# A change to a kernel

A Trainium2 kernel in Tile for eight cores. Each change is traced through the code before it is run; then its result is given, and at the end why.

## The inputs

From the reference program:

~~~python
kernel_name = 'mk_decoder_preln_d1_seqx_r4_ea51df'
~~~

The reference program's inputs, by name, type and shape, before any split over the cores:

~~~text
x: bfloat16 [4, 1024, 256]
ctx_1024: bfloat16 [4, 64, 256]
L0_attn_W_qkv: bfloat16 [256, 768]
L0_attn_b_qkv: bfloat16 [768]
L0_attn_W_out: bfloat16 [256, 256]
L0_attn_b_out: bfloat16 [256]
L0_xattn_Wq: bfloat16 [256, 256]
L0_xattn_bq: bfloat16 [256]
L0_xattn_Wk: bfloat16 [256, 256]
L0_xattn_bk: bfloat16 [256]
L0_xattn_Wv: bfloat16 [256, 256]
L0_xattn_bv: bfloat16 [256]
L0_xattn_Wo: bfloat16 [256, 256]
L0_xattn_bo: bfloat16 [256]
L0_ffn_W_fc: bfloat16 [1024, 256]
L0_ffn_ln_w: bfloat16 [1024]
L0_ffn_ln_b: bfloat16 [1024]
L0_ffn_W_proj: bfloat16 [256, 1024]
~~~

## The kernel

This version passes the check below.

~~~python
import numpy as np
import concourse.bass as bass
from concourse import mybir
F32 = mybir.dt.float32
BF16 = mybir.dt.bfloat16
ACTF = mybir.ActivationFunctionType
ALU = mybir.AluOpType
AXX = mybir.AxisListType.X
P = 128
E = 256
H = 16
D = 16
HID = 1024
LN_EPS = 1e-5
ALL8 = ("core_a", "core_b", "hbm")
def input_shard_spec():
    return {
        "x": (("core_a", "core_b"), "hbm", None),
        "ctx_1024": (("core_a", "core_b"), None, None),
        "L0_ffn_W_fc": (ALL8, None),
        "L0_ffn_W_proj": (None, ALL8),
        "L0_ffn_ln_w": (ALL8,),
        "L0_ffn_ln_b": (ALL8,),
    }
def peer(arm, src_rank, dst_rank):
    from concourse.libnrt import PhysicalAddress, get_dma_mask_from_physical, logical_to_physical_core_id
    base = arm.logical - arm.logical % 8
    src = logical_to_physical_core_id(base + src_rank, arm.node_id_4)
    dst = logical_to_physical_core_id(base + dst_rank, arm.node_id_4)
    pa = PhysicalAddress.from_phys(dst, node_id=arm.node_id_4)
    return pa.pnc, pa.rid, get_dma_mask_from_physical(src, dst)
def kernel(tc, ins, outs):
    from contextlib import ExitStack
    with ExitStack() as st:
        build(tc, ins, outs[0], st)
def build(tc, ins, out, st):
    nc = tc.nc
    V, A, T, G = nc.vector, nc.scalar, nc.tensor, nc.gpsimd
    cpool = st.enter_context(tc.tile_pool(name="const", bufs=1))
    wpool = st.enter_context(tc.tile_pool(name="work", bufs=2))
    ppool = st.enter_context(tc.tile_pool(name="probs", bufs=8))
    psS = st.enter_context(tc.tile_pool(name="psS", bufs=2, space=bass.MemoryType.PSUM))
    psO = st.enter_context(tc.tile_pool(name="psO", bufs=1, space=bass.MemoryType.PSUM))
    psM = st.enter_context(tc.tile_pool(name="psM", bufs=2, space=bass.MemoryType.PSUM))
    def misc(shape, dt=F32):
        return psM.tile(shape, dt, name="misc")
    def bigp(shape):
        return psS.tile(shape, F32, name="S")
    def const(shape, dt, name):
        return cpool.tile(shape, dt, name=name)
    A.preload_act_table_set("natural_log_exp_and_others")
    xv = ins["x"][0].rearrange("(p t) d -> p t d", t=4)
    xt = [const([P, n, E], BF16, f"xt{i}") for i, n in enumerate((1, 1, 2))]
    xs = [xt[0][:, 0, :], xt[1][:, 0, :], xt[2][:, 0, :], xt[2][:, 1, :]]
    hm = np.zeros((P, 140), np.float32)
    hm[:, :128] = np.eye(P)
    for p in range(P):
        hm[p, 128 + p // 16] = 1.0
        hm[p, 136 + p // 16 % 4] = 1.0
    import ml_dtypes
    cst_d = nc.inline_tensor(hm.astype(ml_dtypes.bfloat16), name="cst_d")
    cst = const([P, 140], BF16, "cst")
    ident = cst[:, 0:128]
    wq = ins["L0_attn_W_qkv"][:, :].rearrange("(k p) n -> p k n", p=P)
    wqkv = [const([P, 2, E], BF16, f"wqkv{i}") for i in range(3)]
    borow = const([1, E], BF16, "borow")
    nc.sync.dma_start(out=xt[0][:], in_=xv[:, 0:1, :])
    A.dma_start(out=wqkv[0][:], in_=wq[:, :, 0:256])
    nc.sync.dma_start(out=cst[:], in_=cst_d[:, :])
    bqc = const([P, 2], BF16, "bqc")
    A.dma_start(out=bqc[:], in_=ins["L0_attn_b_qkv"][0:256].rearrange("(c p) -> p c", p=P))
    nc.sync.dma_start(out=xt[1][:], in_=xv[:, 1:2, :])
    A.dma_start(out=wqkv[1][:], in_=wq[:, :, 256:512])
    nc.sync.dma_start(out=xt[2][:], in_=xv[:, 2:4, :])
    nc.sync.dma_start(out=wqkv[2][:], in_=wq[:, :, 512:768])
    epsc = const([P, 1], F32, "epsc")
    V.memset(epsc[:], LN_EPS)
    mhalf = const([P, 2], F32, "mhalf")
    ones_b = const([P, P], BF16, "ones_b")
    V.memset(ones_b[:], 1.0)
    ones_f = const([P, P], F32, "ones_f")
    scr = const([P, 512], BF16, "scr")
    V.memset(scr[:], 0.0)
    b2row = const([P, E], BF16, "b2row")
    bqf = const([P, 2], F32, "bqf")
    KV = [const([P, 2, 528], BF16, f"KV{g}") for g in range(4)]
    def Kap(t, c):
        return KV[t // 2][:, t % 2, c * P:(c + 1) * P]
    def Vap(t):
        return KV[t // 2][:, t % 2, 256:528].rearrange("p (h e) -> p h e", e=17)
    mask4 = const([P, 4, P], BF16, "mask4")
    mask8 = const([P, 8, P], BF16, "mask8")
    xnT = [const([P, 2, P], BF16, f"xnT{u}") for u in range(4)]
    Qm = [const([P, 2, 4, P], BF16, f"Qm{u}") for u in range(4)]
    QT = [const([P, 2, P], BF16, f"QT{u}") for u in range(4)]
    def rstd_pool(var, n, rs=None):
        if rs is None:
            rs = wpool.tile([P, n], F32, name="ln_rs")
        G.tensor_tensor(rs[:], var, mhalf[:, :n], ALU.pow)
        return rs
    def stats(t, mv):
        bs = wpool.tile([P, 6], F32, name="u_bs")
        V.bn_stats(bs[:], xs[t])
        V.bn_aggr(mv, bs[:])
    def rstd_act(mv, n):
        lg = wpool.tile([P, n], F32, name="u_lg")
        A.activation(lg[:], mv, ACTF.Ln, bias=epsc[:])
        rs = wpool.tile([P, n], F32, name="u_rs")
        A.activation(rs[:], lg[:], ACTF.Exp, scale=-0.5)
        return rs
    def unit_norm(t, mean, rs):
        xn = wpool.tile([P, E], BF16, name="u_xn")
        V.tensor_scalar(xn[:], xs[t], mean, rs, ALU.subtract, ALU.mult)
        return xn
    def unit_T(t, xn):
        tp = misc([P, 2, P], BF16)
        for k in range(2):
            T.transpose(tp[:, k, :], xn[:, k * P:(k + 1) * P], ident)
        V.tensor_copy(xnT[t][:], tp[:])
    def unit_q(t, q):
        for c in range(2):
            for k in range(2):
                T.matmul(q[:, c * P:(c + 1) * P], lhsT=wqkv[0][:, k, c * P:(c + 1) * P], rhs=xnT[t][:, k, :],
                         start=(k == 0), stop=(k == 1))
    def unit_k(t, kk):
        for c in range(2):
            for k in range(2):
                T.matmul(kk[:, c * P:(c + 1) * P], lhsT=wqkv[1][:, k, c * P:(c + 1) * P], rhs=xnT[t][:, k, :],
                         start=(k == 0), stop=(k == 1))
    def unit_v(t):
        v = misc([P, E])
        for k in range(2):
            T.matmul(v[:], lhsT=xnT[t][:, k, :], rhs=wqkv[2][:, k, :], start=(k == 0), stop=(k == 1))
        V.tensor_copy(Vap(t)[:, :, 0:16], v[:].rearrange("p (h d) -> p h d", d=16))
    def qmask(u, c):
        V.tensor_tensor(Qm[u][:, c], QT[u][:, c, :].unsqueeze(1).to_broadcast([P, 4, P]), mask4[:], ALU.mult)
    def load_w(name):
        t = const([P, 2, E], BF16, "w_" + name)
        nc.sync.dma_start(out=t[:], in_=ins[name][:, :].rearrange("(k p) n -> p k n", p=P))
        return t
    fcs = const([P, E], BF16, "fcs")
    nc.sync.dma_start(out=fcs[:], in_=ins["L0_ffn_W_fc"][:, :])
    pjs = const([P, 2, P], BF16, "pjs")
    nc.sync.dma_start(out=pjs[:], in_=ins["L0_ffn_W_proj"][:, :].rearrange("(k p) h -> p k h", p=P))
    wout = load_w("L0_attn_W_out")
    ctxt = const([64, E], BF16, "ctxt")
    nc.sync.dma_start(out=ctxt[:], in_=ins["ctx_1024"][0])
    wk2 = load_w("L0_xattn_Wk")
    wq2 = load_w("L0_xattn_Wq")
    wv2 = load_w("L0_xattn_Wv")
    wo2 = load_w("L0_xattn_Wo")
    cols = const([P, 6], BF16, "cols")
    lnwb = const([P, 2], BF16, "lnwb")
    G.dma_start(out=cols[:, 0:2], in_=ins["L0_attn_b_qkv"][512:768].rearrange("(c p) -> p c", p=P))
    boutb = const([P, E], BF16, "boutb")
    G.dma_start(out=boutb[:], in_=ins["L0_attn_b_out"][:].unsqueeze(0).to_broadcast([P, E]))
    G.dma_start(out=lnwb[:, 0:1], in_=ins["L0_ffn_ln_w"][:].unsqueeze(1))
    G.dma_start(out=lnwb[:, 1:2], in_=ins["L0_ffn_ln_b"][:].unsqueeze(1))
    def late_loads():
        G.dma_start(out=cols[:, 2:4], in_=ins["L0_xattn_bv"][:].rearrange("(c p) -> p c", p=P))
        G.dma_start(out=cols[:, 4:6], in_=ins["L0_xattn_bq"][:].rearrange("(c p) -> p c", p=P))
        G.dma_start(out=borow[:], in_=ins["L0_xattn_bo"][:].unsqueeze(0))
    W = {}
    def transpose_w(src, name):
        dst = const([P, 2, E], BF16, name)
        tp = misc([P, 2, E], BF16)
        for o in range(2):
            for k in range(2):
                T.transpose(tp[:, k, o * P:(o + 1) * P], src[:, o, k * P:(k + 1) * P], ident)
        V.tensor_copy(dst[:], tp[:])
        return dst
    def prep_x():
        lr = const([P, 2, P], BF16, "lr")
        sc = const([P, 2], F32, "bsc")
        V.tensor_scalar(sc[:], cols[:, 0:2], 1.0 / 16.0, None, ALU.mult)
        for k in range(2):
            V.tensor_scalar(lr[:, k, :], ones_b[:], sc[:, k:k + 1], None, ALU.mult)
        yield 0, .5, 2
        bp = misc([P, E])
        for k in range(2):
            T.matmul(bp[:], lhsT=lr[:, k, :], rhs=wout[:, k, :], start=(k == 0), stop=(k == 1))
        b1 = const([P, E], F32, "b1")
        V.tensor_tensor(b1[:], bp[:], boutb[:], ALU.add)
        W["b1"] = b1
        yield .26, .33, 1
        ctxT = const([P, 2, 2, 64], BF16, "ctxT")
        ctp = misc([P, 2, 64], BF16)
        for k in range(2):
            T.transpose(ctp[:, k, :], ctxt[:, k * P:(k + 1) * P], cst[0:64, 0:64])
        V.tensor_copy(ctxT[:], ctp[:].unsqueeze(2).to_broadcast([P, 2, 2, 64]))
        yield .25, .2, 1
        wkT = transpose_w(wk2, "wkT")
        yield .26, .33, 1
        K2m = const([P, 2, 8, 64], BF16, "K2m")
        k2 = misc([P, 2, 64])
        for c in range(2):
            for k in range(2):
                T.matmul(k2[:, c, :], lhsT=wkT[:, k, c * P:(c + 1) * P], rhs=ctxT[:, k, 0, :],
                         start=(k == 0), stop=(k == 1))
        k2s = const([P, 2, 64], BF16, "k2s")
        V.tensor_copy(k2s[:], k2[:])
        yield .16, .15, 1
        for c in range(2):
            V.tensor_tensor(K2m[:, c], k2s[:, c, :].unsqueeze(1).to_broadcast([P, 8, 64]),
                            mask8[:, :, 0:64], ALU.mult)
            yield 0, .34, 1
        W["wqT"] = transpose_w(wq2, "wqT")
        W["bq2"] = const([P, 2], F32, "bq2f")
        V.tensor_copy(W["bq2"][:], cols[:, 4:6])
        W["K2m"] = K2m
        yield .26, .4, 1
        wvT = transpose_w(wv2, "wvT")
        yield .26, .33, 1
        v2 = misc([P, E])
        for k in range(2):
            T.matmul(v2[:], lhsT=ctxT[:, k, :, :], rhs=wvT[:, k, :], start=(k == 0), stop=(k == 1))
        v2v = v2[:].rearrange("p (pr two d) -> p pr two d", two=2, d=16)
        for i in range(2):
            hs = slice(64 * i, 64 * i + 64)
            V.tensor_copy(V2x[hs, :, i, 0:16], v2v[hs, :, i, :])
        W["V2ok"] = 1
        yield .26, .4, 1
        W["woT"] = transpose_w(wo2, "woT")
        yield .26, .33, 1
        bp = misc([1, E])
        for k in range(2):
            T.matmul(bp[:], lhsT=cols[:, 2 + k:3 + k], rhs=W["woT"][:, k, :], start=(k == 0), stop=(k == 1))
        V.tensor_tensor(b2row[0:1, :], bp[:], borow[:], ALU.add)
        W["b2"] = b2row
        yield .35, .33, 1
    V2x = const([P, 8, 2, 17], BF16, "V2x")
    xb = const([P, 4, E], BF16, "xb")
    asum = const([P, 2], F32, "asum")
    gall = const([P, 8, 2], F32, "gall")
    wsh = const([P, 770], BF16, "wsh")
    wts = const([P, 8, 770], BF16, "wts")
    lnwf = const([P, 2], F32, "lnwf")
    def prep_pool():
        G.memset(V2x[:], 0.0)
        for i in range(2):
            G.memset(V2x[64 * i:64 * i + 64, :, i, 16:17], 1.0)
        G.memset(wsh[:, 512:513], 1.0)
        G.memset(wsh[:, 513:514], -1.0)
        G.tensor_copy(lnwf[:], lnwb[:])
        yield 0, 0, 1
        while "b1" not in W:
            yield 0, 0, 1
        for t in range(4):
            G.tensor_tensor(xb[:, t, :], xs[t], W["b1"][:], ALU.add)
            yield 0, 0, 1
        W["xb"] = 1
    def prep_f(cc):
        V.tensor_reduce(asum[:, 0:1], fcs[:], AXX, ALU.add, apply_absolute_value=True)
        V.tensor_reduce(asum[:, 1:2], pjs[:].rearrange("p a b -> p (a b)"), AXX, ALU.add, apply_absolute_value=True)
        cc.remote_dma_broadcast_einops(gall[:].rearrange("p r w -> p r w"), asum[:], remote_sem=cc.sems[2],
                                       repeat="R p f -> S p R f")
        cc.wait_inc(cc.sems[2], 16, acquire=[gall[:]])
        yield 0, .7, 14
        gsum = const([P, 2], F32, "gsum")
        V.tensor_reduce(gsum[:], gall[:].rearrange("p r w -> p w r"), AXX, ALU.add)
        yield 0, .1, 1
        gm = misc([P, 2])
        T.matmul(gm[:], lhsT=ones_f[:], rhs=gsum[:], start=True, stop=True)
        thr = const([P, 2, 2], F32, "thr")
        V.tensor_scalar(thr[:, :, 0], gm[:], 1.0 / (HID * E), 1e-6, ALU.mult, ALU.add)
        V.tensor_scalar(thr[:, :, 1], thr[:, :, 0], -0.5, None, ALU.mult)
        V.tensor_scalar(thr[:, :, 0], thr[:, :, 0], 0.5, None, ALU.mult)
        yield .1, .4, 1
        tern = []
        for wi, w in enumerate((fcs[:], pjs[:].rearrange("p a b -> p (a b)"))):
            ta = const([P, E], BF16, f"ta{wi}")
            tb = const([P, E], BF16, f"tb{wi}")
            V.tensor_scalar(ta[:], w, thr[:, wi, 1:2], 1.0, ALU.is_ge, ALU.subtract)
            V.tensor_scalar(tb[:], w, thr[:, wi, 0:1], None, ALU.is_gt)
            V.tensor_tensor(tb[:], tb[:], ta[:], ALU.add)
            tern.append(tb)
            yield 0, .6, 2
        tp = misc([P, 2, 2, P], BF16)
        for wi in range(2):
            for k in range(2):
                T.transpose(tp[:, wi, k, :], tern[wi][:, k * P:(k + 1) * P], ident)
        V.tensor_copy(wsh[:, 0:256], tp[:, 0])
        wp0 = const([P, E], BF16, "wp0")
        V.tensor_copy(wp0[:], tp[:, 1])
        yield .26, .4, 1
        G.tensor_scalar(wsh[:, 256:512], wp0[:], lnwf[:, 0:1], None, ALU.mult)
        G.tensor_scalar(wsh[:, 514:770], wp0[:], lnwf[:, 1:2], None, ALU.mult)
        cc.remote_dma_broadcast_einops(wts[:], wsh[:], remote_sem=cc.sems[3], repeat="R p f -> S p R f")
        cc.wait_inc(cc.sems[3], 16, acquire=[wts[:]])
        yield 0, 0, 9
        wsum = const([P, 4, 512], F32, "wsum")
        for t in range(4):
            for k, o in ((0, 256), (1, 514)):
                G.tensor_tensor(wsum[:, t, k * E:(k + 1) * E], wts[:, 2 * t, o:o + 256], wts[:, 2 * t + 1, o:o + 256],
                                ALU.add)
                yield 0, 0, 1
        for a, c in ((0, 1), (2, 3), (0, 2)):
            for k in range(2):
                ks = slice(k * E, (k + 1) * E)
                G.tensor_tensor(wsum[:, a, ks], wsum[:, a, ks], wsum[:, c, ks], ALU.add)
                yield 0, 0, 1
        W["wsum"] = wsum
        yield 0, 0, 1
        for k in range(2):
            col_sum(k)
            yield .5, .35, 2
        for b in range(2):
            add_c0(b)
            yield 0, 0, 1
    def col_sum(k):
        for nm in ("c0", "cs")[k:k + 1]:
            cs = misc([P, E])
            T.matmul(cs[:], lhsT=ones_f[:], rhs=W["wsum"][:, 0, (1 - k) * E:(2 - k) * E], start=True, stop=True)
            W[nm] = const([P, E], F32, nm + "f")
            V.tensor_copy(W[nm][:], cs[:])
    rall = const([P, 8, H], F32, "rall")
    cnt = const([P, 2], F32, "cnt")
    def normalise(O, idx=None):
        Ov = O[:, 0:272].rearrange("p (h e) -> p h e", e=17)
        if idx is None:
            r = wpool.tile([P, H], F32, name="rl")[:]
        else:
            r = rall[:, idx, :]
        V.reciprocal(r, Ov[:, :, 16])
        ao = wpool.tile([P, E], BF16, name="ao")
        V.tensor_tensor(ao[:].rearrange("p (h d) -> p h d", d=16), Ov[:, :, 0:16],
                        r.unsqueeze(2).to_broadcast([P, H, D]), ALU.mult)
        return ao
    def o_sum(b):
        o = wpool.tile([P, 272], F32, name="osum")
        V.tensor_copy(o[:], Ob[b][1][:, 0:272])
        yield
        V.tensor_tensor(o[:], o[:], Ob[b][0][:, 0:272], ALU.add)
        yield o
    def count_safe(j, idxs):
        n = len(idxs) * H
        r = rall[:, idxs[0]:idxs[-1] + 1, :].rearrange("p a h -> p (a h)")
        ok = wpool.tile([P, n], F32, name=f"ok{j}")
        V.tensor_scalar(ok[:], r, 1e-22, None, ALU.is_ge)
        ok2 = wpool.tile([P, n], F32, name=f"okb{j}")
        V.scalar_tensor_tensor(ok2[:], r, 1e22, ok[:], ALU.is_le, ALU.mult, accum_out=cnt[:, j:j + 1])
    def safe_count(cm, j):
        T.matmul(cm, lhsT=ones_f[:], rhs=cnt[:, j:j + 1], start=(j == 0), stop=(j == 1), skip_group_check=True)
        if j == 1:
            V.tensor_scalar(flag[:], cm[0:1, :], P * 8 * H - 0.5, None, ALU.is_gt)
    flag = const([1, 1], mybir.dt.int32, "flag")
    def safe_transpose(p):
        tp = misc([P, 8, P], BF16)
        for i in range(8):
            T.transpose(tp[:, i, :], p[:, i * P:(i + 1) * P], ident)
        pT = wpool.tile([P, 8, P], BF16, name="pT")
        V.tensor_copy(pT[:], tp[:])
        return pT
    def recompute():
        ds = bass.ds
        qall = const([P, 8, P], BF16, "qall")
        qw = const([P, 16, P], BF16, "qw")
        osb = const([P, 16, 17], F32, "osb")
        xall = const([P, 4, E], F32, "xall")
        gall2 = const([P, 4, 8 * P], BF16, "gall2")
        xcall = const([P, 4, E], F32, "xcall")
        yall = const([P, 4, E], BF16, "yall")
        for u in range(4):
            V.tensor_copy(qall[:, 2 * u:2 * u + 2, :], QT[u][:])
        with tc.For_i(0, 4) as b:
            for c in range(2):
                for g in range(2):
                    V.tensor_tensor(qw[:, c * 8 + g * 4:c * 8 + g * 4 + 4, :],
                                    qall[:, ds(b * 2 + c, 1), :].to_broadcast([P, 4, P]),
                                    mask8[:, g * 4:g * 4 + 4, :], ALU.mult)
            with tc.For_i(0, 16) as h:
                S = bigp([P, 8 * P])
                for kb in range(8):
                    T.matmul(S[:, kb * P:(kb + 1) * P], lhsT=qw[:, ds(h, 1), :].rearrange("p a q -> p (a q)"),
                             rhs=KV[kb // 2][:, kb % 2, ds((h // 8) * P, P)], start=True, stop=True)
                m = wpool.tile([P, 1], F32, name="rmax")
                V.tensor_reduce(m[:], S[:], AXX, ALU.max)
                V.tensor_scalar(m[:], m[:], -1.0, None, ALU.mult)
                p = wpool.tile([P, 8 * P], BF16, name="psafe")
                A.activation(p[:], S[:], ACTF.Exp, bias=m[:])
                pT = safe_transpose(p)
                o = misc([P, 17])
                for kb in range(8):
                    T.matmul(o[:], lhsT=pT[:, kb, :], rhs=KV[kb // 2][:, kb % 2, ds(h * 17 + 256, 17)],
                             start=(kb == 0), stop=(kb == 7))
                V.tensor_copy(osb[:, ds(h, 1), :].rearrange("p a e -> p (a e)"), o[:])
            aoT = transpose_act(normalise(osb[:].rearrange("p h e -> p (h e)")), "aoT", False)
            X = misc([P, E])
            T.matmul(X[:], lhsT=ident, rhs=xb[:, ds(b, 1), :].rearrange("p a e -> p (a e)"), start=True, stop=False,
                     skip_group_check=True)
            for k in range(2):
                T.matmul(X[:], lhsT=aoT[:, k, :], rhs=wout[:, k, :], start=False, stop=(k == 1), skip_group_check=True)
            mv, rs = ln_stats(X[:])
            q2T = x_q(transpose_act(ln_norm(X[:], mv, rs), "xn2T", False))
            S = bigp([P, 2, 512])
            for c in range(2):
                T.matmul(S[:, c, :], lhsT=q2T[:, c, :], rhs=W["K2m"][:, c].rearrange("p h m -> p (h m)"),
                         start=True, stop=True)
            Sv = S[:].rearrange("p c (h m) -> p (c h) m", m=64)
            m = wpool.tile([P, H], F32, name="xmax")
            V.tensor_reduce(m[:], Sv, AXX, ALU.max)
            sh = wpool.tile([P, H, 64], F32, name="xshift")
            V.tensor_tensor(sh[:], Sv, m[:].unsqueeze(2).to_broadcast([P, H, 64]), ALU.subtract)
            p = wpool.tile([P, 8 * P], BF16, name="psafe")
            A.activation(p[:], sh[:].rearrange("p h m -> p (h m)"), ACTF.Exp, scale=0.25)
            pT = safe_transpose(p)
            O2 = misc([P, 512])
            for pr in range(8):
                T.matmul(O2[:, pr * 34:(pr + 1) * 34], lhsT=pT[:, pr, :], rhs=V2x[:, pr, :, :],
                         start=(pr == 0), stop=True, skip_group_check=True)
            x_proj(X, transpose_act(normalise(O2), "ao2T", False))
            xv = xall[:, ds(b, 1), :].rearrange("p a e -> p (a e)")
            V.tensor_copy(xv, X[:])
            mv, rs = ln_stats(xv)
            xT = transpose_act(ln_norm(xv, mv, rs), "xn3s", False)
            xc = xcall[:, ds(b, 1), :].rearrange("p a e -> p (a e)")
            V.tensor_tensor(xc, xv, W["c0"][:], ALU.add)
            S = bigp([P, 8, P])
            for t in range(8):
                for k in range(2):
                    T.matmul(S[:, t, :], lhsT=wts[:, t, k * P:(k + 1) * P], rhs=xT[:, k, :],
                             start=(k == 0), stop=(k == 1))
            gs = wpool.tile([P, 8, P], BF16, name="gs")
            A.activation(gs[:].rearrange("p t q -> p (t q)"), S[:].rearrange("p t q -> p (t q)"), ACTF.Gelu)
            V.tensor_copy(gall2[:, ds(b, 1), :].rearrange("p a e -> p (a e)"), gs[:].rearrange("p t q -> p (t q)"))
            Gt["safe"] = gs
            y_stat("safe")
            y_main("safe")
            sm, rs = y_rs("safe")
            V.scalar_tensor_tensor(yall[:, ds(b, 1), :].rearrange("p a e -> p (a e)"), y_mid("safe", sm)[:], rs[:], xc,
                                   ALU.mult, ALU.add)
        for i in range(3):
            V.tensor_copy(Gt[i][:].rearrange("p t q -> p (t q)"), gall2[:, i, :])
            V.tensor_copy(x2c[i][:], xcall[:, i, :])
        V.tensor_copy(yout[0][:], yall[:, 0, :])
        return xall[:, 3, :]
    def evac(dst, src, tail):
        if tail:
            A.activation(dst, src, ACTF.Copy)
        else:
            V.tensor_copy(dst, src)
    def transpose_pe(src):
        tp = misc([P, 2, P], BF16)
        for k in range(2):
            T.transpose(tp[:, k, :], src[:, k * P:(k + 1) * P], ident)
        return tp
    def transpose_act(src, name, tail):
        tp = misc([P, 2, P], BF16)
        for k in range(2):
            T.transpose(tp[:, k, :], src[:, k * P:(k + 1) * P], ident)
        dst = wpool.tile([P, 2, P], BF16, name=name)
        evac(dst[:], tp[:], tail)
        return dst
    ln_n = [0]
    bs9 = [const([P, 9], F32, f"bs9_{i}") for i in range(2)]
    def ln_stats(src, mv=None, rs=None):
        bs = bs9[ln_n[0] % 2]
        ln_n[0] += 1
        if mv is None:
            mv = wpool.tile([P, 2], F32, name="c_mv")
        V.bn_stats(bs[:, 0:6], src)
        V.bn_aggr(mv[:], bs[:])
        return mv, rstd_pool(mv[:, 1:2], 1, rs)
    def ln_norm(src, mv, rs):
        xn = wpool.tile([P, E], BF16, name="c_xn")
        V.tensor_scalar(xn[:], src, mv[:, 0:1], rs[:], ALU.subtract, ALU.mult)
        return xn
    xn3T = [const([P, 2, P], BF16, f"xn3T{b}") for b in range(4)]
    x2c = [const([P, E], F32, f"x2c{b}") for b in range(4)]
    yout = [const([P, E], BF16, f"yout{b}") for b in range(4)]
    def chain(b):
        ao = normalise([*o_sum(b)][1], b)
        yield 0, 2.0, 1
        aoT = transpose_act(ao, "aoT", False)
        yield .13, .2, 1
        while "xb" not in W:
            yield 0, 0, 1
        pr = misc([P, E])
        for k in range(2):
            T.matmul(pr[:], lhsT=aoT[:, k, :], rhs=wout[:, k, :], start=(k == 0), stop=(k == 1))
        V.tensor_tensor(x2c[b][:], pr[:], xb[:, b, :], ALU.add)
        mv, rs = ln_stats(x2c[b][:])
        yield .26, .85, 2
        xn = ln_norm(x2c[b][:], mv, rs)
        yield 0, .45, 2 if b < 2 else 1
        xn2T = transpose_act(xn, "xn2T", False)
        yield .13, .2, 1
        while "K2m" not in W:
            yield 0, 0, 1
        q2T = x_q(xn2T)
        yield .26, .4, 1
        for hf in range(2):
            x_S(b, hf, q2T)
            if hf or b < 2:
                yield .26, 0, 1
        pts = [x_exp(b, hf) for hf in range(2)]
        yield -.4, 0, 1
        while "V2ok" not in W:
            yield 0, 0, 1
        for hf in range(2):
            x_PV(b, hf, pts[hf])
        yield .2, 0, 1
        ao2 = normalise(W["O2", b], 4 + b)
        yield 0, .6, 1
        ao2T = transpose_act(ao2, "ao2T", False)
        yield .13, .2, 1
        while "b2" not in W:
            yield 0, 0, 1
        pr = misc([P, E])
        T.matmul(pr[:], lhsT=ones_b[:], rhs=W["b2"][:], start=True, stop=False)
        for k in range(2):
            T.matmul(pr[:], lhsT=ao2T[:, k, :], rhs=W["woT"][:, k, :], start=False, stop=(k == 1))
        V.tensor_tensor(x2c[b][:], pr[:], x2c[b][:], ALU.add)
        mv, rs = ln_stats(x2c[b][:])
        yield .4, .85, 2 if b < 2 else 1
        xn3 = ln_norm(x2c[b][:], mv, rs)
        yield 0, .45, 2 if b < 2 else 1
        tp = misc([P, 2, P], BF16)
        for k in range(2):
            T.transpose(tp[:, k, :], xn3[:, k * P:(k + 1) * P], ident)
        V.tensor_copy(xn3T[b][:], tp[:])
        yield .13, .2, 1
    def x_proj(X, ao2T):
        T.matmul(X[:], lhsT=ones_b[:], rhs=W["b2"][:], start=False, stop=False, skip_group_check=True)
        for k in range(2):
            T.matmul(X[:], lhsT=ao2T[:, k, :], rhs=W["woT"][:, k, :], start=False, stop=(k == 1),
                     skip_group_check=True)
    def add_c0(b):
        G.tensor_tensor(x2c[b][:], x2c[b][:], W["c0"][:], ALU.add)
    def tail_chain(rest, osum3):
        b = 3
        ao = normalise(next(osum3), b)
        gelu(0)
        hidden(1, range(0, 3))
        aoT = transpose_act(ao, "aoT", False)
        X = psO.tile([P, 512], F32, name="O0")[:, 0:E]
        T.matmul(X[:], lhsT=ident, rhs=xb[:, b, :], start=True, stop=False, skip_group_check=True)
        hidden(1, range(3, 5))
        for k in range(2):
            T.matmul(X[:], lhsT=aoT[:, k, :], rhs=wout[:, k, :], start=False, stop=(k == 1), skip_group_check=True)
        mv, rs = ln_stats(X[:])
        hidden(1, range(5, 8))
        rest(1)
        gelu(1)
        yM[0] = psO.tile([P, 512], F32, name="O1")[:]
        y_stat(0)
        sm0 = wpool.tile([P, 3], F32, name="sm")
        xn = ln_norm(X[:], mv, rs)
        var0 = y_var(0, sm0)
        y_stat(1)
        rs0 = rstd_pool(var0[:], 1)
        rest(1)
        y_main(0, range(0, 1))
        xn2T = transpose_act(xn, "xn2T", False)
        y_main(0, range(1, 4))
        var1 = y_var(1, sm1)
        q2T = x_q(xn2T)
        rest(99)
        add_c0(2)
        y_main(0, range(4, 8))
        Stile["x", b, 1] = bigp([P, 4, P])[:]
        x_S(b, 0, q2T)
        x_S(b, 1, q2T)
        pt0 = x_exp(b, 0)
        pt1 = x_exp(b, 1)
        rstd_pool(var1[:], 1, rs1)
        y_fin(0, y_mid(0, sm0), rs0)
        hidden(2, range(0, 5))
        x_PV(b, 0, pt0)
        hidden(2, range(5, 8))
        x_PV(b, 1, pt1)
        gelu(2)
        count_safe(0, range(0, 7))
        cm = misc([P, 256])
        y_main(1, range(0, 4))
        keep_warm(cm[:, 64:], 22, 48)
        safe_count(cm[:, 0:1], 0)
        ao2 = normalise(W["O2", b], 7)
        count_safe(1, [7])
        tp = transpose_pe(ao2)
        y_main(1, range(4, 8))
        ao2T = wpool.tile([P, 2, P], BF16, name="ao2T")
        V.tensor_copy(ao2T[:], tp[:])
        safe_count(cm[:, 0:1], 1)
        x_proj(X, ao2T)
        keep_warm(bigp([P, 512]), 2, 256)
        y_mid(1, sm1, tt1)
        y_main(2)
        ln_stats(X[:], mv3, rs3)
        safe = nc.values_load(flag[:], min_val=0, max_val=1)
        with tc.If(safe, preferred_fallthrough_block=False) as guard:
            pass
        with guard.Else():
            V.tensor_copy(X[:], recompute())
            ln_stats(X[:], mv3, rs3)
            y_stat(1)
            y_rs(1, sm1, rs1)
            yM[1] = bigp([P, 512])
            y_main(1)
            y_mid(1, sm1, tt1)
            y_main(2)
        y_stat(2)
        xn3 = ln_norm(X[:], mv3, rs3)
        tp = transpose_pe(xn3)
        V.tensor_copy(xn3T[b][:], tp[:])
        pieces = (range(0, 2), range(2, 5), range(5, 8))
        yS[3] = [misc([P, 2, P]), bigp([P, 8, P]), bigp([P, 8, P])]
        Gt[3] = const([P, 8, P], BF16, "G3")
        for S, ts in zip(yS[3], pieces):
            for t in ts:
                for k in range(2):
                    T.matmul(S[:, t - ts[0], :], lhsT=wts[:, t, k * P:(k + 1) * P], rhs=xn3T[3][:, k, :],
                             start=(k == 0), stop=(k == 1))
        for S, ts in zip(yS[3], pieces):
            A.activation(Gt[3][:, ts[0]:ts[-1] + 1, :], S[:, 0:len(ts), :], ACTF.Gelu)
        y_fin(1, tt1, rs1)
        send([0], 4)
        send([1], 5)
        sm2, rs2 = y_rs(2)
        tt2 = y_mid(2, sm2)
        V.tensor_tensor(x2c[b][:], X[:], W["c0"][:], ALU.add)
        y_fin(2, tt2, rs2)
        send([2], 6)
        y_stat(3, range(0, 2))
        y_main(3, range(0, 1))
        y_stat(3, range(2, 5))
        y_main(3, range(1, 2))
        y_stat(3, range(5, 8))
        y_main(3, range(2, 8))
        sm3, rs3b = y_rs(3)
        y_fin(3, y_mid(3, sm3), rs3b)
        send([3], 7)
    def x_q(xn2T):
        q2 = misc([P, 2, P])
        q2T = wpool.tile([P, 2, P], BF16, name="q2T")
        for c in range(2):
            for k in range(2):
                T.matmul(q2[:, c, :], lhsT=W["wqT"][:, k, c * P:(c + 1) * P], rhs=xn2T[:, k, :],
                         start=(k == 0), stop=(k == 1))
        V.tensor_tensor(q2T[:], q2[:], W["bq2"][:].unsqueeze(2).to_broadcast([P, 2, P]), ALU.add)
        return q2T
    def x_S(b, hf, q2T):
        if ("x", b, hf) not in Stile:
            Stile["x", b, hf] = misc([P, 4, P])[:]
        S = Stile["x", b, hf]
        for g in range(4):
            T.matmul(S[:, g, :], lhsT=W["K2m"][:, hf, 2 * g:2 * g + 2, :].rearrange("p h m -> p (h m)"),
                     rhs=q2T[:, hf, :], start=True, stop=True)
    def x_exp(b, hf):
        pt = wpool.tile([P, 4, P], BF16, name="pt2")
        A.activation(pt[:], Stile.pop(("x", b, hf)), ACTF.Exp, scale=0.25)
        return pt
    def x_PV(b, hf, pt):
        if hf == 0:
            W["O2t", b] = misc([P, 512])
        O2 = W["O2t", b]
        for j in range(4):
            pr = hf * 4 + j
            T.matmul(O2[:, pr * 34:(pr + 1) * 34], lhsT=pt[:, j, :], rhs=V2x[:, pr, :, :],
                     start=(pr == 0), stop=True, skip_group_check=True)
        if hf == 1:
            W["O2", b] = O2
    Gt, yS, yP, yM = {}, {}, {}, {}
    mv3, rs3, sm1, rs1, tt1 = (const([P, n], F32, nm) for n, nm in
                               ((2, "mv3"), (1, "rs3"), (3, "sm1"), (1, "rs1"), (E, "tt1")))
    def hidden(b, ts=range(8)):
        if (b, ts[0] // 4) not in yS:
            yS[b, ts[0] // 4] = S = bigp([P, 8, P])
            if len(ts) != 4:
                yS[b, 1] = S
        S = yS[b, ts[0] // 4]
        for t in ts:
            for k in range(2):
                T.matmul(S[:, t, :], lhsT=wts[:, t, k * P:(k + 1) * P], rhs=xn3T[b][:, k, :],
                         start=(k == 0), stop=(k == 1))
    def gelu(b):
        if b not in Gt:
            Gt[b] = const([P, 8, P], BF16, f"G{b}")
        g = Gt[b]
        for hf in range(2):
            hs = slice(hf * 4, hf * 4 + 4)
            A.activation(g[:, hs, :], yS[b, hf][:, hs, :], ACTF.Gelu)
    def y_stat(b, ts=range(8)):
        if ts[0] == 0:
            yP[b] = misc([P, 512])
        y = yP[b]
        g = Gt[b]
        for t in ts:
            T.matmul(y[:, 0:128], lhsT=g[:, t, :], rhs=g[:, t, :], start=(t == 0), stop=(t == 7),
                     skip_group_check=True)
            T.matmul(y[:, 128:130], lhsT=g[:, t, :], rhs=wts[:, t, 512:514], start=False, stop=(t == 7),
                     skip_group_check=True)
    def y_main(b, ts=range(8)):
        if b not in yM:
            yM[b] = bigp([P, 2, 512])[:, 0, :] if b == "safe" else psO.tile([P, 512], F32, name="O1")[:]
        g = Gt[b]
        for t in ts:
            T.matmul(yM[b][:, 0:256], lhsT=g[:, t, :], rhs=wts[:, t, 256:512], start=(t == 0), stop=(t == 7),
                     skip_group_check=True)
    def y_var(b, sm):
        y = yP[b]
        dg = wpool.tile([P, P], F32, name="dg")
        V.tensor_scalar(sm[:, 0:2], y[:, 128:130], 1.0 / HID, None, ALU.mult)
        V.scalar_tensor_tensor(dg[:], y[:, 0:128], 1.0 / HID, ident, ALU.mult, ALU.mult, accum_out=sm[:, 2:3])
        nm = wpool.tile([P, 1], F32, name="nm")
        V.tensor_scalar(nm[:], sm[:, 0:1], sm[:, 1:2], LN_EPS, ALU.mult, ALU.add)
        var = wpool.tile([P, 1], F32, name="var")
        V.tensor_tensor(var[:], nm[:], sm[:, 2:3], ALU.add)
        return var
    def y_rs(b, sm=None, rs=None):
        if sm is None:
            sm = wpool.tile([P, 3], F32, name="sm")
        return sm, rstd_pool(y_var(b, sm)[:], 1, rs)
    def y_mid(b, sm, tt=None):
        if tt is None:
            tt = wpool.tile([P, E], F32, name="tt")
        V.scalar_tensor_tensor(tt[:], W["cs"][:], sm[:, 1:2], yM[b][:, 0:256], ALU.mult, ALU.add)
        return tt
    def y_fin(b, tt, rs):
        V.scalar_tensor_tensor(yout[b][:], tt[:], rs[:], x2c[b][:], ALU.mult, ALU.add)
    every = [const([P, 7, E], BF16, f"every{b}") for b in range(4)]
    ov = out[:, :, :].flatten_outer_dims().rearrange("(r p t) d -> p r t d", r=8, t=4)
    def send(blocks, sem):
        cc = W["cc"]
        for arm in tc.SwitchCoreId([mybir.EngineType.Pool, mybir.EngineType.SP], n=128):
            r = arm.logical % 8
            if r == 0:
                for b in blocks:
                    nc.sync.dma_start(out=ov[:, 0, b, :], in_=yout[b][:])
                n = len(blocks) * sum(bin(peer(arm, s, 0)[2]).count("1") for s in range(1, 8))
                cc.wait_inc(cc.sems[sem], n, acquire=[every[b][:] for b in blocks])
                for b in blocks:
                    nc.sync.dma_start(out=ov[:, 1:8, b, :], in_=every[b][:])
            else:
                pid, rid, mask = peer(arm, r, 0)
                for b in blocks:
                    cc.remote_dma(every[b][:, r - 1, :], yout[b][:], remote_sem=cc.sems[sem],
                                  pid=pid, routing_id=rid, dma_engine_mask=mask)
    tiles = [(b, kb, c) for b in range(4) for kb in range(8) for c in range(2)]
    Stile = {}
    Ob = {}
    def emit_S(i, fill=0):
        b, kb, c = tiles[i]
        S = bigp([P, 2, 512])
        for g in range(2 if fill else 0):
            rows = slice(64 * g, 64 * g + 64)
            T.matmul(S[:, g, 0:fill], lhsT=Kap(kb, c)[rows], rhs=scr[rows, 0:fill], start=True, stop=True)
        for g in range(2):
            rows = slice(64 * g, 64 * g + 64)
            T.matmul(S[:, g, :], lhsT=Kap(kb, c)[rows], rhs=Qm[b][rows, c].rearrange("p h q -> p (h q)"),
                     start=True, stop=True)
        Stile[i] = S
    def emit_exp(i):
        pt = ppool.tile([P, 8, P], BF16, name="pt")
        A.activation(pt[:].rearrange("p h q -> p (h q)"), Stile.pop(i)[:].rearrange("p g n -> p (g n)"), ACTF.Exp)
        return pt
    def emit_PV(i, pt):
        b, kb, c = tiles[i]
        if b not in Ob:
            Ob[b] = [psO.tile([P, 512], F32, name=f"O{g}") for g in range(2)]
        first, last = i % 16 == 0, i % 16 >= 14
        for j in range(8):
            h = c * 8 + j
            for g in range(2 if i < 62 else 1):
                rows = slice(64 * g, 64 * g + 64) if i < 62 else slice(0, P)
                T.matmul(Ob[b][g][:, h * 17:h * 17 + 17], lhsT=pt[rows, j, :], rhs=Vap(kb)[rows, h, :],
                         start=(first and j == 0), stop=last, skip_group_check=True)
    class Lane:
        def __init__(self, gen, start=0, force=False, urgent=False):
            self.gen, self.ready, self.force, self.urgent, self.live = gen, start, force, urgent, True
        def step(self):
            try:
                c = next(self.gen)
                return c
            except StopIteration:
                self.live = False
                return None
    class Side:
        def __init__(self):
            self.lanes, self.pe, self.dve, self.spent = [], 0.5, 1.0, 0
        def pump(self, i):
            self.pe = min(self.pe + .4, .45)
            self.spent = 0
            self.dve = min(self.dve + 0.85, 1.0)
            for l in self.lanes:
                while l.live and l.ready <= i and (l.force or l.urgent and i >= 46 or (self.pe > 0 and self.dve > 0)):
                    c = l.step()
                    if c is not None:
                        self.pe -= c[0]
                        self.spent += max(c[0], 0)
                        self.dve -= c[1]
                        l.ready = i + c[2]
            self.lanes = [l for l in self.lanes if l.live]
        def drain(self, n):
            while self.lanes and n > 0:
                n -= 1
                self.lanes[0].step()
                self.lanes = [l for l in self.lanes if l.live]
    def qmasks(u):
        for c in range(2):
            qmask(u, c)
            yield 0, .34, 1
    def qpart(t):
        q = misc([P, E])
        unit_q(t, q)
        for c in range(2):
            V.tensor_scalar(QT[t][:, c, :], q[:, c * P:(c + 1) * P], bqf[:, c:c + 1], None, ALU.add)
    def kpart(t):
        kk = misc([P, E])
        unit_k(t, kk)
        V.tensor_copy(KV[t // 2][:, t % 2, 0:256], kk[:])
    def keep_warm(out, n, width):
        for _ in range(n):
            T.matmul(out[:, 0:width], lhsT=scr[:, 0:P], rhs=scr[:, 0:width], start=True, stop=True)
    def startup():
        wu = bigp([P, 2, 512])
        keep_warm(wu[:, 0, :], 74, 48)
        G.tensor_copy(mask4[:], cst[:, 136:140].unsqueeze(2).to_broadcast([P, 4, P]))
        for g in range(2):
            G.memset(KV[g][:, :, 256:528].rearrange("p s (h e) -> p s h e", e=17)[:, :, :, 16:17], 16.0)
        G.memset(mhalf[:], -0.5)
        G.memset(ones_f[:], 1.0)
        G.memset(b2row[:], 0.0)
        for bs in bs9:
            G.memset(bs[:], 0.0)
            G.memset(bs[:, 8:9], E * LN_EPS)
        G.tensor_copy(mask8[:], cst[:, 128:136].unsqueeze(2).to_broadcast([P, 8, P]))
        mv = const([P, 4, 2], F32, "mv")
        stats(0, mv[:, 0, :])
        rs0 = rstd_act(mv[:, 0, 1:2], 1)
        V.tensor_copy(bqf[:], bqc[:])
        xn0 = unit_norm(0, mv[:, 0, 0:1], rs0[:])
        stats(1, mv[:, 1, :])
        rs1 = rstd_act(mv[:, 1, 1:2], 1)
        unit_T(0, xn0)
        q = misc([P, E])
        unit_q(0, q)
        for c in range(2):
            A.activation(QT[0][:, c, :], q[:, c * P:(c + 1) * P], ACTF.Identity, bias=bqf[:, c:c + 1])
        kk = misc([P, E])
        unit_k(0, kk)
        stats(2, mv[:, 2, :])
        stats(3, mv[:, 3, :])
        A.activation(KV[0][:, 0, 0:256], kk[:], ACTF.Copy)
        rs = rstd_act(mv[:, 2:4, 1], 2)
        qmask(0, 0)
        keep_warm(wu[:, 1, :], 28, 48)
        xn1 = unit_norm(1, mv[:, 1, 0:1], rs1[:])
        emit_S(0)
        qmask(0, 1)
        unit_T(1, xn1)
        kk = misc([P, E])
        unit_k(1, kk)
        emit_S(1)
        xn2 = unit_norm(2, mv[:, 2, 0:1], rs[:, 0:1])
        V.tensor_copy(KV[0][:, 1, 0:256], kk[:])
        xn3 = unit_norm(3, mv[:, 3, 0:1], rs[:, 1:2])
        unit_T(2, xn2)
        return xn3
    def units(cc, xn3):
        unit_v(0)
        kpart(2)
        yield .52, .66, 1
        unit_T(3, xn3)
        unit_v(1)
        pair_send(cc, 0)
        yield .4, .5, 1
        kpart(3)
        yield .26, .33, 1
        unit_v(2)
        yield .26, .33, 1
        unit_v(3)
        pair_send(cc, 1)
        late_loads()
        yield .26, .33, 1
    def qlane(u):
        qpart(u)
        yield .26, .5, 1
        yield from qmasks(u)
    def pair_send(cc, g):
        for arm in tc.SwitchCoreId([ENG.Pool], n=128):
            r = arm.logical % 8
            pid, rid, mask = peer(arm, r, r ^ 1)
            cc.remote_dma(KV[2 + g][:].rearrange("p s n -> p (s n)"), KV[g][:].rearrange("p s n -> p (s n)"),
                          remote_sem=cc.sems[g], pid=pid, routing_id=rid, dma_engine_mask=mask)
            cc.wait_inc(cc.sems[g], bin(peer(arm, r ^ 1, r)[2]).count("1"), acquire=[KV[2 + g][:]])
    ENG = mybir.EngineType
    shared = [KV[2], KV[3], gall, wts] + every
    with tc.collective(replica_groups=[list(range(8))], shared_outs=[e[:] for e in shared], sems=8) as cc:
        with tc.manual_schedule(engines={ENG.PE, ENG.Activation, ENG.DVE, ENG.Pool}):
            side = Side()
            W["cc"] = cc
            un = Lane(units(cc, startup()), 0, True)
            pf = Lane(prep_f(cc), 9)
            side.lanes = [un, Lane(prep_pool(), 6, True), Lane(qlane(1), 5, True), Lane(qlane(2), 20),
                          Lane(qlane(3), 36), Lane(prep_x(), 6), pf]
            pvq = []
            def pv():
                i, pt = pvq.pop(0)
                emit_PV(i, pt)
                if i % 16 == 15 and i < 63:
                    l = Lane(chain(i // 16), i + (5 if i < 47 else 4), urgent=i == 47)
                    side.dve -= l.step()[1]
                    side.lanes.insert(len(side.lanes) - (1 if side.lanes and side.lanes[-1].gen is pf.gen else 0), l)
            for i in range(64):
                pvq.append((i, emit_exp(i)))
                if i + 2 < 64:
                    emit_S(i + 2, max(0, min(512, int(450 - 1800 * side.spent)) // 32 * 32))
                if i % 16 == 0 and i > 0:
                    pv()
                elif i % 16 >= 2 or i < 16 and i > 0:
                    for _ in range(2 if len(pvq) > 2 else 1):
                        pv()
                if i < 62:
                    side.pump(i)
                elif i == 62:
                    while len(pvq) > 1:
                        pv()
                    osum3 = o_sum(3)
                    next(osum3)
                    hidden(0, range(0, 2))
            while len(pvq) > 1:
                pv()
            hidden(0, range(2, 4))
            pv()
            hidden(0, range(4, 8))
            tail_chain(side.drain, osum3)
~~~

## The check

Each version is built for the chip and then run in the instruction-level simulator with its race detector on. The run must end, and the outputs must be finite and agree with the reference within bounds. A version can fail by a data race, a semaphore race, a deadlock, NaN or inf, wrong values, a read of memory that it has not written, or a refusal by the build. The simulator fills memory that was never written with NaN and refuses most reads of bytes that still belong to an earlier tile. Tile gives a tile its slot at its first write; tiles of one tag take their slots in the order in which the code first writes them, while other ready work may be reordered; a deadlock over slots is found when the kernel is built.

## Change 1, to the kernel above

~~~diff
--- before.py
+++ after.py
@@ -511,6 +511,8 @@
         for k in range(2):
             T.matmul(pr[:], lhsT=ao2T[:, k, :], rhs=W["woT"][:, k, :], start=False, stop=(k == 1))
         V.tensor_tensor(x2c[b][:], pr[:], x2c[b][:], ALU.add)
+        if b == 2:
+            yield 0, .4, 0
         mv, rs = ln_stats(x2c[b][:])
         yield .4, .85, 2 if b < 2 else 1
         xn3 = ln_norm(x2c[b][:], mv, rs)
@@ -533,29 +535,29 @@
         gelu(0)
         hidden(1, range(0, 3))
         aoT = transpose_act(ao, "aoT", False)
+        rest(1)
         X = psO.tile([P, 512], F32, name="O0")[:, 0:E]
         T.matmul(X[:], lhsT=ident, rhs=xb[:, b, :], start=True, stop=False, skip_group_check=True)
         hidden(1, range(3, 5))
         for k in range(2):
             T.matmul(X[:], lhsT=aoT[:, k, :], rhs=wout[:, k, :], start=False, stop=(k == 1), skip_group_check=True)
         mv, rs = ln_stats(X[:])
+        rest(1)
         hidden(1, range(5, 8))
-        rest(1)
         gelu(1)
         yM[0] = psO.tile([P, 512], F32, name="O1")[:]
         y_stat(0)
         sm0 = wpool.tile([P, 3], F32, name="sm")
         xn = ln_norm(X[:], mv, rs)
+        y_stat(1)
+        rest(1)
+        xn2T = transpose_act(xn, "xn2T", False)
+        y_main(0, range(0, 4))
         var0 = y_var(0, sm0)
-        y_stat(1)
         rs0 = rstd_pool(var0[:], 1)
-        rest(1)
-        y_main(0, range(0, 1))
-        xn2T = transpose_act(xn, "xn2T", False)
-        y_main(0, range(1, 4))
-        var1 = y_var(1, sm1)
         q2T = x_q(xn2T)
         rest(99)
+        var1 = y_var(1, sm1)
         add_c0(2)
         y_main(0, range(4, 8))
         Stile["x", b, 1] = bigp([P, 4, P])[:]
@@ -573,20 +575,21 @@
         count_safe(0, range(0, 7))
         cm = misc([P, 256])
         y_main(1, range(0, 4))
-        keep_warm(cm[:, 64:], 22, 48)
+        keep_warm(cm[:, 64:], 8, 48)
         safe_count(cm[:, 0:1], 0)
         ao2 = normalise(W["O2", b], 7)
         count_safe(1, [7])
         tp = transpose_pe(ao2)
-        y_main(1, range(4, 8))
         ao2T = wpool.tile([P, 2, P], BF16, name="ao2T")
         V.tensor_copy(ao2T[:], tp[:])
         safe_count(cm[:, 0:1], 1)
+        y_main(1, range(4, 7))
         x_proj(X, ao2T)
+        y_main(1, range(7, 8))
+        ln_stats(X[:], mv3, rs3)
         keep_warm(bigp([P, 512]), 2, 256)
         y_mid(1, sm1, tt1)
         y_main(2)
-        ln_stats(X[:], mv3, rs3)
         safe = nc.values_load(flag[:], min_val=0, max_val=1)
         with tc.If(safe, preferred_fallthrough_block=False) as guard:
             pass
~~~

### Trace

1. The diff, in order.
 - chain(b): for b == 2, a `yield 0, .4, 0` between the second residual add into `x2c[2]` and `ln_stats`.
 - tail_chain, first part: `rest(1)` moves before X (tag O0), and another moves before `hidden(1, range(5, 8))`.
 - tail_chain, middle: `y_stat(1)` moves ahead of `y_var(0, sm0)`. The "xn2T" transpose and `y_main(0, range(0, 4))` now also come before `y_var(0)`. `y_var(1, sm1)` moves after `x_q` and `rest(99)`. This touches tag "misc" in psM and bank tag O1.
 - tail_chain, late part: `keep_warm(cm[:, 64:], 22, 48)` becomes 8. `y_main(1, ...)` is split as 4..6 and 7 around `x_proj`. `ln_stats(X[:], mv3, rs3)` moves ahead of the warm matmuls and `y_mid(1)`.

2. The chain yield. Does the split leave `x2c[2]` half done? The add `V.tensor_tensor(x2c[b][:], pr[:], x2c[b][:], ALU.add)` is already emitted, and it is also the last read of `pr`. `ln_stats` follows in the next step of the same generator. `rest(99)` still precedes `add_c0(2)`, so it can run the remaining steps. Nothing is skipped by this yield on its own.

3. The first moved `rest(1)`. It comes after `transpose_act(ao, "aoT", False)`, whose misc tile is copied out by `evac` at once. At that point tail_chain itself holds no misc tile, so a chain step that takes one has room. The second moved call also comes before yP[0] exists. No blockage from these two.

4. Slots of "misc". `psM` has `bufs=2`, and psS (2 × 4 KiB), psO (2 × 2 KiB) and psM (2 × 2 KiB) fill the 16 KiB of PSUM per partition, as the Trainium skill's PSUM page sizes it. So exactly two misc tiles can be live.
 - `y_stat(0)`: `yP[b] = misc([P, 512])` takes one slot. Its only readers are the two vector instructions in `y_var(0)` that read `y[:, 128:130]` and `y[:, 0:128]`.
 - `y_stat(1)`: takes the other slot. Its readers are in `y_var(1)`.
 - In the old text `y_var(0)` stood before `y_stat(1)`, so slot one was free for the "xn2T" transpose. `y_var(1)` stood before `x_q`, so slot two was free for q2.

5. The new text after `y_stat(1)`. `rest(1)` may take a further misc tile, depending on where the lane stands. Whatever it does, `transpose_act(xn, "xn2T", False)` then runs `tp = misc([P, 2, P], BF16)`, whose first write is `T.transpose` on PE. Both slots belong to yP[0] and yP[1], and neither has had a reader emitted. Can either be released first? yP[0] is released only after `y_var(0)`, which is now written below the transpose and below `y_main(0, range(0, 4))`. yP[1] is released still later.

6. Could the vector engine reach `y_var(0)` anyway? Its data is ready after `y_stat(0)`, so a free scheduler might hoist it. The region is under `tc.manual_schedule(engines={ENG.PE, ENG.Activation, ENG.DVE, ENG.Pool})`, which names both PE and DVE, and the code around it places each instruction by hand. Read that way, the written order is the queue order. The DVE queue then holds ln_norm(X), the copy `V.tensor_copy(dst, src)` from tp (tail is False), then y_var(0). The copy waits for the transposes on PE. The transposes wait for a misc slot. The slot waits for y_var(0), which is behind the copy. The Trainium skill's PSUM page calls the VectorE queue strict FIFO, so hardware cannot step around it. The cycle is closed: copy → transpose → slot → y_var(0) → copy.

7. Does a third tile or a dead handle open the cycle? yP[0] remains referenced by `y_var(0, sm0)`, so its release cannot be placed earlier. If the intervening `rest(1)` step takes misc, it meets the same wall sooner. No path frees a slot.

8. The remaining places, briefly.
 - `y_main(1, range(4, 7))` and `range(7, 8)` keep start at t=0 and stop at t=7 in O1, while `x_proj` writes O0, a different bank.
 - `ln_stats(X[:], mv3, rs3)` still follows `x_proj`, and `mv3` is read after the If.
 - 8 warm matmuls write cm columns 64..111 only, with start set, before `safe_count` starts its own group in column 0.
 - `y_mid(1)` still precedes `y_main(2)`, which takes the next O1 tile.

9. Weighing. The misc cycle does not depend on data or timing and is met when slots are assigned at build. The other hunks show no fault. The one doubt is whether the manual schedule may hoist `y_var(0)` over the copy; the named engines speak against it. The forecast is a deadlock over the two misc slots.

Verdict before the run: it deadlocks (chance of passing: 6 in 100).

### Result

The version deadlocked.

~~~text
concourse.bass_interp.DeadlockException: Deadlock detected!
Tile misc_2840 (needed by I-2841, InstMatmult from kernel.py::450) is waiting for a slot of tag 'misc' (without tag= or offset=, a tile's tag is its name) of pool 'psM' (bufs=2); all of that tag's slots are held by misc_2801, misc_2821.
If the tiles on a line above must be live at the same time, raise bufs= for their tag or give some of them another tag.
Core 0, ins I-2842, InstMatmult from kernel.py::450 deadlocked waiting for instruction I-2841, InstMatmult from kernel.py::450 to start in instruction I-2842
Core 0, ins I-2844, InstTensorCopy from kernel.py::441 deadlocked waiting for instruction I-2842, InstMatmult from kernel.py::450 to complete in instruction I-2844
Core 0, ins I-2844, InstTensorCopy from kernel.py::441 deadlocked waiting for instruction I-2841, InstMatmult from kernel.py::450 to complete in instruction I-2844
Core 0, ins I-2845, InstMatmult from kernel.py::701 deadlocked waiting for instruction I-2842, InstMatmult from kernel.py::450 to start in instruction I-2845
Core 0, ins I-2846, InstMatmult from kernel.py::701 deadlocked waiting for instruction I-2845, InstMatmult from kernel.py::701 to start in instruction I-2846
Core 0, ins I-2847, InstMatmult from kernel.py::701 deadlocked waiting for instruction I-2846, InstMatmult from kernel.py::701 to start in instruction I-2847
Core 0, ins I-2850, InstTensorScalarPtr from kernel.py::706 deadlocked waiting for instruction I-2844, InstTensorCopy from kernel.py::441 to start in instruction I-2850
Core 0, ins I-2851, InstTensorScalarPtr from kernel.py::707 deadlocked waiting for instruction I-2850, InstTensorScalarPtr from kernel.py::706 to start in instruction I-2851
Core 0, ins I-2853, InstTensorScalarPtr from kernel.py::709 deadlocked waiting for instru
~~~

## Why change 1 failed

Another version passed the same check. Against the failing version:

~~~diff
--- before.py
+++ after.py
@@ -444,8 +444,8 @@
         for k in range(2):
             T.transpose(tp[:, k, :], src[:, k * P:(k + 1) * P], ident)
         return tp
-    def transpose_act(src, name, tail):
-        tp = misc([P, 2, P], BF16)
+    def transpose_act(src, name, tail, pool=None):
+        tp = pool.tile([P, 2, P], BF16, name="S") if pool else misc([P, 2, P], BF16)
         for k in range(2):
             T.transpose(tp[:, k, :], src[:, k * P:(k + 1) * P], ident)
         dst = wpool.tile([P, 2, P], BF16, name=name)
@@ -551,26 +551,27 @@
         xn = ln_norm(X[:], mv, rs)
         y_stat(1)
         rest(1)
-        xn2T = transpose_act(xn, "xn2T", False)
+        xn2T = transpose_act(xn, "xn2T", False, psS)
         y_main(0, range(0, 4))
         var0 = y_var(0, sm0)
         rs0 = rstd_pool(var0[:], 1)
-        q2T = x_q(xn2T)
+        q2T = x_q(xn2T, bigp)
         rest(99)
         var1 = y_var(1, sm1)
         add_c0(2)
         y_main(0, range(4, 8))
-        Stile["x", b, 1] = bigp([P, 4, P])[:]
+        for hf in range(2):
+            Stile["x", b, hf] = bigp([P, 4, P])[:]
         x_S(b, 0, q2T)
         x_S(b, 1, q2T)
         pt0 = x_exp(b, 0)
         pt1 = x_exp(b, 1)
         rstd_pool(var1[:], 1, rs1)
         y_fin(0, y_mid(0, sm0), rs0)
-        hidden(2, range(0, 5))
+        hidden(2, range(0, 4))
         x_PV(b, 0, pt0)
-        hidden(2, range(5, 8))
         x_PV(b, 1, pt1)
+        hidden(2, range(4, 8))
         gelu(2)
         count_safe(0, range(0, 7))
         cm = misc([P, 256])
@@ -633,8 +634,8 @@
         sm3, rs3b = y_rs(3)
         y_fin(3, y_mid(3, sm3), rs3b)
         send([3], 7)
-    def x_q(xn2T):
-        q2 = misc([P, 2, P])
+    def x_q(xn2T, alloc=misc):
+        q2 = alloc([P, 2, P])
         q2T = wpool.tile([P, 2, P], BF16, name="q2T")
         for c in range(2):
             for k in range(2):
@@ -667,10 +668,8 @@
     mv3, rs3, sm1, rs1, tt1 = (const([P, n], F32, nm) for n, nm in
                                ((2, "mv3"), (1, "rs3"), (3, "sm1"), (1, "rs1"), (E, "tt1")))
     def hidden(b, ts=range(8)):
-        if (b, ts[0] // 4) not in yS:
-            yS[b, ts[0] // 4] = S = bigp([P, 8, P])
-            if len(ts) != 4:
-                yS[b, 1] = S
+        if ts[0] == 0:
+            yS[b, 0] = yS[b, 1] = bigp([P, 8, P])
         S = yS[b, ts[0] // 4]
         for t in ts:
             for k in range(2):
~~~

The failing order emits `y_stat(0)`, `y_stat(1)` and `xn2T = transpose_act(xn, "xn2T", False)` before `var0 = y_var(0, sm0)`. Pool psM has `bufs=2` for tag "misc". `yP[0]` and `yP[1]` take both slots. They are misc_2801 and misc_2821 by count: the 16 matmuls of `y_stat(0)`, the tiles `sm0` and "c_xn" and one DVE instruction fill the ids 2802 to 2820 between them.

The transpose needs a third tile, misc_2840, for I-2841. The only readers of `yP[0]` are in `y_var(0)`: I-2850 and I-2851, at lines 706 and 707, which follow the four matmuls of `y_main(0, range(0, 4))`. The message has I-2850 waiting for the copy I-2844 to start, and I-2844 waiting for I-2841 and I-2842. The cycle is slot, transpose, copy, `y_var(0)`, slot.

The deciding rule is that a slot returns only after its tile's last access, here a read, and that DVE instructions keep the written order inside a `manual_schedule` region that names DVE. The first half is the tile pool's behaviour; the message itself shows only that the two slots are still held. The second comes from `manual_schedule` naming DVE and from the I-2850 line.

In the earlier passing kernel, `y_var(0, sm0)` stood before `y_stat(1)`, which left a slot free for the transpose.

The repair cures the fault. `transpose_act(xn, "xn2T", False, psS)` draws its tile from tag "S", where `gelu(0)` and `gelu(1)`, written earlier, have already read the tiles `yS[0, 0]` and `yS[1, 0]`. `x_q(xn2T, bigp)` relieves "misc" further, but whether it is needed was not run.

On a chip. The build stops while the instructions are being ordered, so no program exists and nothing reaches a chip.

The trace in hindsight. The cause named is the real one. Steps 4 to 6 decided it: two slots, two unread `yP` tiles, and the copy ahead of `y_var(0)` on DVE.

Step 1 is false in "`rest(1)` moves before X (tag O0), and another moves": the old text has two `rest(1)` calls and the new has three, so one is added. Step 3 inherits this with "the first moved `rest(1)`"; its finding stands.

Step 6 read the written order from `manual_schedule`, an unseen behaviour of the builder. The message settles that doubt, since I-2850 waits for I-2844 to start. Step 5 left open whether the third `rest(1)` takes a misc tile; the message names misc_2840 at the transpose as the first tile refused. No second fault was named.

To carry over. When a hand-ordered kernel's PSUM work is reordered, count the live tiles of each tag at every new tile's first write, and check that a tile's last access does not wait, through data or the written order of its engine, for the first write that needs its slot.
